# A change to a kernel

A Trainium2 kernel in raw Bass. Each change is traced through the code before it is run; then its result is given, and at the end why.

## The inputs

The reference program's inputs, by name, type and shape:

~~~text
x: float32 [6250, 512]
src: int32 [100000]
dst: int32 [100000]
L0_gnn_eps: float32 []
L0_gnn_W1: float32 [512, 1024]
L0_gnn_b1: float32 [1024]
L0_gnn_g1: float32 [1024]
L0_gnn_be1: float32 [1024]
L0_gnn_W2: float32 [1024, 512]
L0_gnn_b2: float32 [512]
L0_gnn_g2: float32 [512]
L0_gnn_be2: float32 [512]
L1_gnn_W: float32 [512, 512]
L1_gnn_b: float32 [512]
L1_gnn_gamma: float32 [512]
L1_gnn_beta: float32 [512]
~~~

## The kernel

This version passes the check below. Parts that the changes do not touch are left out, as marked.

~~~python
import concourse.bass as bass
from concourse import mybir
from contextlib import ExitStack
F32 = mybir.dt.float32
F32R = mybir.dt.float32r
BF16 = mybir.dt.bfloat16
I16 = mybir.dt.int16
I32 = mybir.dt.int32
ALU = mybir.AluOpType
ACT = mybir.ActivationFunctionType
AX = mybir.AxisListType
BN_EPS = 1e-05
LN_EPS = 1e-05
P = 128
class Shapes:
    def __init__(self, n, d, e, h):
        self.N, self.D, self.E, self.H = n, d, e, h
        self.NT = max(k for k in range(1, P + 1) if n % (2 * k) == 0 and (n // (2 * k)) % 2 == 1)
        self.TILES = n // self.NT
        self.PAIRS = self.TILES // 2
        self.W = 2 * self.NT
        self.STEP_TILES = max(k for k in range(1, 6) if self.TILES % k == 0)
        self.CHUNKS = -(-e // P)
        mean = e / self.TILES
        self.WINDOW = -int(-(mean + 3.5 * mean**0.5 + P - 1) // P)
# ... lines 26 to 33 left out
        self.SPLIT = (8, 2)
# ... lines 35 to 37 left out
    def rows_of_step(self, dram, i):
        step = self.STEP_TILES * self.NT
        return dram[i * step:(i + 1) * step, :].rearrange("(p u) d -> p u d", u=self.STEP_TILES)
    def split_places(self, layer):
        return [2 * k + 1 for k in range(self.SPLIT[layer])]
    def order(self, layer):
        split = self.split_places(layer)
        whole = [p for p in range(self.WINDOW) if p not in split]
        order = whole[:1]
        for k, p in enumerate(whole[1:]):
            order += [p] + split[k:k + 1]
        return order
def sprayed(count):
    most = count // 16 * 16
    return [part for part in ((0, most), (most, count)) if part[0] < part[1]]
class PhaseSemaphores:
    def __init__(self, nc, ctx, label):
        self.nc, self.label, self.sems = nc, label, []
        ctx.callback(self.clear)
    def __call__(self, name):
        self.sems.append(self.nc.alloc_semaphore(f"{self.label}_{name}"))
        return self.sems[-1]
    def clear(self):
        self.nc.clear_and_free_semaphores(self.sems)
        self.nc.all_engine_barrier()
class Setup:
    def __init__(self, nc, z, m, sem, at, room):
        self.nc, self.z, self.m = nc, z, m
        T, R = z.TILES, z.ROW_BLOCKS
        top = at
        def place(name, shape, dt, offset):
            return nc.alloc_sbuf_tensor_at(f"setup_{name}", shape, dt, offset=offset)
        def sb(name, shape, dt=F32, size=4):
            nonlocal at
            for n in shape[1:]:
                size *= n
            at += -(-size // 32) * 32
            assert at - top <= room
            return place(name, shape, dt, at - -(-size // 32) * 32)
# ... lines 77 to 91 left out
        self.first = sb("first", [1, T + 2])
# ... lines 93 to 133 left out
    def sync(self, sp):
        z, m = self.z, self.m
        R = z.ROW_BLOCKS
# ... lines 137 to 139 left out
        def rows(edges, after, a, b):
            return edges[a * P * P + after:b * P * P + after].rearrange("(b p c) -> p b c", p=P, c=P)
# ... lines 142 to 145 left out
        for out, edges, after, landed in ((self.dst_rows, m.dst_d, 0, self.dst_in), (self.src_rows, m.src_d, 0, self.src_in),
                                          (self.next_rows, m.dst_d, 1, self.next_in)):
            sp.dma_start(out[0:tail, R - 1, :], edges[full + after:rest + after].rearrange("(p c) -> p c", c=P)
                         ).then_inc(landed, 16)
            sp.dma_start(out[tail:tail + 1, R - 1, 0:z.E - rest - after], edges[rest + after:z.E][None, :]
                         ).then_inc(landed, 16)
        sp.dma_start(self.next_rows[:, 0:R - 1, :], rows(m.dst_d, 1, 0, R - 1)).then_inc(self.next_in, 16)
        sp.wait_ge(self.src_done, 1)
# ... lines 154 to 170 left out
    def gpsimd(self, pool):
        nc, z, m = self.nc, self.z, self.m
        T, R = z.TILES, z.ROW_BLOCKS
# ... lines 174 to 190 left out
        pool.wait_ge(self.first_staged, 1)
        nc.gpsimd.sem_inc(self.waited, 1)
    def tensor(self, pe):
        nc, z, m = self.nc, self.z, self.m
        T, R = z.TILES, z.ROW_BLOCKS
        def turn(out, rows, b):
            at = b * P if b * P < self.HALF else b * P - self.HALF
            return nc.tensor.transpose(out[b * P >= self.HALF][:, at:at + P], rows[:, b, :], m.ident[:])
# ... lines 199 to 231 left out
    def vector(self, dve):
        nc, z, m = self.nc, self.z, self.m
        T, R = z.TILES, z.ROW_BLOCKS
        step = [0]
        def link(instruction):
            step[0] += 1
            instruction.then_inc(self.dve_step, 1)
            dve.wait_ge(self.dve_step, step[0])
        first, flags = self.first, self.flags
# ... lines 241 to 268 left out
        dve.wait_ge(self.falls_counted, 1)
        link(nc.vector.tensor_tensor(flags[:, 1:2], flags[:, 0:1], self.falls_ps, ALU.add))
        link(nc.vector.tensor_scalar(flags[:, 1:2], flags[:, 1:2], 1.0, None, ALU.min))
        nc.vector.tensor_scalar(flags[:, 3:4], flags[:, 1:2], 4.0 * z.N, None, ALU.mult).then_inc(self.shift_known, 1)
        link(nc.vector.tensor_scalar(flags[:, 2:3], flags[:, 1:2], -1.0, 1.0, ALU.mult, ALU.add))
        nc.vector.tensor_scalar(m.first[:, 0:T], first[:, 1:T + 1], flags[:, 2:3], None, ALU.mult)
        nc.vector.memset(m.first[:, T:], 0)
        for out, base, more in ((m.groups, 1.0, z.ALL_GROUPS - 1.0), (m.rounds, 1.0, z.PAIRS - 1.0),
                                (m.last_place, z.WINDOW - 1.0, -1.0), (m.per_pair, 0.0, float(z.CHUNKS))):
            nc.vector.tensor_scalar(out, flags[:, 1:2], more, base, ALU.mult, ALU.add)
        for n, (a, b) in enumerate(((0, self.HALF), (self.HALF, z.CHUNKS))):
            dve.wait_ge(self.dst_turned, 1)
            nc.vector.tensor_copy(m.dst_t[:, a:b], self.dst_ps[n][:, 0:b - a])
# ... lines 282 to 302 left out
        for S, table in zip(z.SLOTS, m.need):
# ... lines 304 to 315 left out
def gather_phase(nc, z, m, layer):
    KM = z.KH if layer == 0 else z.KD
    OWN_PARTS = 16 * len(sprayed(z.NT))
    SPLIT = z.SPLIT[layer]
    WINDOW = z.WINDOW
    SPLIT_AT, ORDER = z.split_places(layer), z.order(layer)
    WHOLE_AT = [p for p in range(WINDOW) if p not in SPLIT_AT]
    HALVES = KM // 2
    USES = z.PAIRS * z.ALL_GROUPS
    S = z.SLOTS[layer]
    BLOCKS, PART = z.CHUNKS // S, z.CHUNKS % S
    ENDS = -(-S // z.BLOCK)
    CUT = S // 2 // z.BLOCK * z.BLOCK
    STAGED = ((0, CUT), (CUT, S))
    STAGINGS = BLOCKS + (PART > 0)
    assert PART <= CUT and ORDER[-1] in WHOLE_AT
    PER_TILE = WINDOW // 2
    USED_START = PER_TILE + 1
    w_hi, w_lo = (m.w1_hi, m.w1_lo) if layer == 0 else (m.w3_hi, m.w3_lo)
    W_PARTS = z.KD * z.H // z.D if layer == 0 else 1
    table = m.x_d if layer == 0 else m.x1_d
    stats, bn_tmp = (m.stats1, m.bn_tmp1) if layer == 0 else (m.stats3, m.bn_tmp3)
    PRODUCT_AT = ({9: 0, WINDOW: 1}, {6: 2, 12: 3}) if layer == 0 else ({9: 0}, {6: 1})
    with ExitStack() as ctx:
        sb = lambda name, shape, dt=F32: ctx.enter_context(nc.sbuf_tensor(f"{name}_{layer}", shape, dt))
        sem = PhaseSemaphores(nc, ctx, f"gather{layer}")
        two = lambda name: [sem(f"{name}{h}") for h in range(2)]
        if layer == 0:
            ctx.enter_context(nc.sbuf_tensor("more_slots", [P, S - z.W2_SLOTS, z.D], F32))
# ... lines 345 to 364 left out
        landed = sem("landed")
# ... lines 366 to 370 left out
        split_lo = sem("split_lo")
# ... lines 372 to 382 left out
        stats_done = sem("stats_done")
# ... lines 384 to 386 left out
        ended = sem("ended")
# ... lines 388 to 398 left out
        AHEAD = 2 if layer == 0 else 0
        assert SPLIT % 2 == 0
        PRODUCT_BANKS = 1 if layer == 0 else 2
        def prod_ps(b, last):
            return m.bank(4 if b % 2 == 0 or layer == 0 and not last else 0 if layer == 0 else 5)
        def tiles(i, h):
            return 2 * i + h
        def flat(blocks):
            return blocks.rearrange("p k n -> p (k n)")
        def slot(s):
            return ring[:, s * z.D:(s + 1) * z.D]
        def within(engine, value, most, why):
            return nc.s_assert_within(engine.snap(value), 0, most, skip_runtime_bounds_check_because=why)
        def of_use(engine, i, groups, g):
            return within(engine, i * groups + g, USES - 1, "i and g count below the pairs and the groups")
        def first_chunk(engine, tile, g):
            first = engine.value_load(m.first[:, bass.ds(tile, 1)], min_val=0, max_val=z.CHUNKS - WINDOW)
            return within(engine, first + g * z.STRIDE, z.CHUNKS - WINDOW + 1, "first is 0 unless there is but one group")
        def of_chunk(engine, first, place):
            at = within(engine, (first + place) % S * z.D, (S - 1) * z.D, "a slot of the ring")
            return ring[:, bass.ds(at, z.D)]
        def tile_done(v, h):
            return 2 * PER_TILE * v + USED_START + PER_TILE * (h + 1)
        def tile_done_before(v, h):
            return 2 * PER_TILE * v + USED_START + PER_TILE * (h - 1)
        with nc.Block(name=f"gather{layer}") as block:
            @block.sync
            def _(sp):
# ... lines 427 to 430 left out
                def land(r, b, a, e):
                    for s in range(a, e):
                        sp.wait_ge(gathered[s], 16 * (r * (BLOCKS + (s < PART)) + b) + 16)
                        nc.sync.sem_inc(landed, 1)
                def stage(part, b):
                    a, e = STAGED[part]
                    sp.dma_start(staged[:, a:e], m.src_tab[:, bass.ds(b * S + a, e - a)]).then_inc(staged_in[part], 16)
                with sp.Fori(0, rounds) as r:
# ... lines 439 to 442 left out
                    if PART:
                        land(r, BLOCKS, 0, PART)
                        sp.wait_ge(staged_in[1], sp.snap(16 * STAGINGS * r + 16 * BLOCKS))
                        for part in range(2):
                            stage(part, 0)
                for part in range(2):
                    sp.wait_ge(staged_in[part], sp.snap(16 * STAGINGS * rounds))
                    nc.sync.sem_inc(ended, 1)
                if layer == 1:
                    groups = sp.value_load(m.groups, min_val=1, max_val=z.ALL_GROUPS)
                    sp.wait_ge(used, tile_done(groups * z.PAIRS - 1, 1))
                    nc.sync.sem_inc(ended, 1)
                    for b in range(len(m.own[1])):
                        for out, from_ in m.loads_ahead(1, b):
                            sp.dma_start(out, from_).then_inc(m.own_ahead[1][b], 16)
            @block.gpsimd
            def _(pool):
                def gather(s):
                    nc.gpsimd.indirect_dma_start(
                        slot(s), None, table, bass.IndirectOffsetOnAxis(ap=staged[:, s:s + 1], axis=0)
                    ).then_inc(gathered[s], 16)
                def slots_of_block(r, b, most):
                    for part, (from_, to) in enumerate(STAGED):
                        if from_ >= most:
                            break
                        pool.wait_ge(staged_in[part], 16 * STAGINGS * r + 16 * b)
                        nc.gpsimd.sem_inc(waited, 1)
                        for a in range(from_, min(to, most), z.BLOCK):
                            e = min(a + z.BLOCK, to, most)
                            end = pool.value_load(m.need[layer][:, bass.ds(b * ENDS + a // z.BLOCK, 1)], min_val=0,
                                                  max_val=2 * WINDOW * z.ALL_GROUPS)
                            pool.wait_ge(used, (end + 1) // 2 + USED_START + r * (PER_TILE * 2 * z.ALL_GROUPS))
                            nc.gpsimd.sem_inc(waited, 1)
                            for s in range(a, e):
                                gather(s)
# ... lines 478 to 481 left out
                if layer == 0:
                    pool.wait_ge(setup.table_out, 16)
                    pool.wait_ge(setup.vecs_done, 1)
                    pool.wait_ge(setup.control_ready, 1)
                    nc.gpsimd.sem_inc(waited, 1)
                for s in range(CUT, S):
                    gather(s)
# ... lines 489 to 498 left out
            def _(dve):
# ... lines 500 to 512 left out
                def low_weight(n, from_, hi, lo):
                    dve.wait_ge(weights_hi, n)
                    nc.vector.tensor_tensor(flat(lo), from_, flat(hi).bitcast(F32), ALU.subtract
                                            ).then_inc(weights_lo, 1)
                def selection(v, h, tile, first):
                    dve.wait_ge(used, tile_done_before(v, h))
                    base = m.tile_bases[:, bass.ds(tile + 1, 1)]
                    nc.vector.tensor_scalar(local[h][:, 0:WINDOW - 1], m.dst_t[:, bass.ds(first, WINDOW - 1)], base, None,
                                            ALU.subtract).then_inc(local_done[h], 1)
                    nc.vector.tensor_scalar(local[h][:, WINDOW - 1:], m.dst_t[:, bass.ds(first + (WINDOW - 1), 1)], base,
                                            m.shift[:, 0:1], ALU.subtract, ALU.add).then_inc(local_done[h], 1)
                    dve.wait_ge(local_done[h], 2 * v + 2)
                    split_local = local[h][:, 1:2 * SPLIT + 1].rearrange("p (k two) -> p k two", two=2)[:, :, 0:1]
                    nc.vector.tensor_tensor(select_r[h][:], m.column_ps[:, None, :].broadcast_to([P, SPLIT, z.NT]),
                                            split_local.broadcast_to([P, SPLIT, z.NT]), ALU.is_equal
                                            ).then_inc(select_done[h], 1)
                    whole_local = local[h][:, 0:2 * SPLIT].rearrange("p (k two) -> p k two", two=2)[:, :, 0:1]
                    nc.vector.tensor_tensor(select[h][:, 0:SPLIT, :], m.column_ps[:, None, :].broadcast_to([P, SPLIT, z.NT]),
                                            whole_local.broadcast_to([P, SPLIT, z.NT]), ALU.is_equal)
                    rest = WINDOW - 2 * SPLIT
                    nc.vector.tensor_tensor(select[h][:, SPLIT:, :], m.column_ps[:, None, :].broadcast_to([P, rest, z.NT]),
                                            local[h][:, 2 * SPLIT:, None].broadcast_to([P, rest, z.NT]), ALU.is_equal
                                            ).then_inc(select_done[h], 1)
                def counts(v, h):
                    dve.wait_ge(select_done[h], 2 * v + 2)
                    with nc.allow_low_precision(reason="counts up to WINDOW are exact in bfloat16"):
                        nc.vector.tensor_reduce(edge_count[h][:, 0, :],
                                                select_r[h][:].bitcast(F32).rearrange("p k n -> p n k"), AX.X, ALU.add)
                        nc.vector.tensor_reduce(edge_count[h][:, 1, :], select[h][:].rearrange("p k n -> p n k"),
                                                AX.X, ALU.add).then_inc(counted[h], 1)
                def low_rows(v, h, first, a, b):
                    for k in range(min(a, SPLIT), min(b, SPLIT)):
                        dve.wait_ge(split_hi, SPLIT * (2 * v + h) + k + 1)
                        high = high_ps[k % 2] if layer == 0 else rows_hi[:, k, :].bitcast(F32)
                        nc.vector.tensor_tensor(rows_lo[:, k, :], of_chunk(dve, first, SPLIT_AT[k]), high, ALU.subtract
                                                ).then_inc(split_lo, 1)
                def read_sums(reads, tile, h):
                    dve.wait_ge(own_in[h], OWN_PARTS * reads + OWN_PARTS)
                    dve.wait_ge(used, tile_done(reads, 0) if h == 0 else tile_done_before(reads, 1))
                    dve.wait_ge(turned, reads + (2 if h == 0 else 1))
                    if layer == 0:
                        weight = m.self_weight[0:z.NT, :]
                    else:
                        nc.vector.tensor_scalar(lone[h][:], count_ps[0:z.NT, bass.ds(tile, 1)], 0.0, None,
                                                ALU.is_equal).then_inc(lone_done, 1)
                        dve.wait_ge(lone_done, 2 * reads + (2 if h == 0 else 1))
                        weight = lone[h][:]
                    nc.vector.scalar_tensor_tensor(sums[h][:], own[h][:], weight, m.bank(h)[0:z.NT, :], ALU.mult,
                                                   ALU.add).then_inc(sums_done[h], 1)
                def low_part(job):
                    dve.wait_ge(product_done, HALVES * job + 1)
                    for b in range(2):
                        dve.wait_ge(hi_done, 2 * job + b + 1)
                        half = slice(b * z.KD // 2, (b + 1) * z.KD // 2)
                        nc.vector.tensor_tensor(
                            sumsT_lo[:, half, :], turn_ps[:, b, 0:z.W * z.KD // 2].rearrange("p (k n) -> p k n", n=z.W),
                            sumsT_hi[:, half, :].bitcast(F32), ALU.subtract).then_inc(lo_done, 1)
                def statistics(job, pair, a, b):
                    for k in range(a, b):
                        dve.wait_ge(out_done, KM * job + k + 1)
                        from_ = hidden[:, k, :] if layer == 0 else m.h3T[:, k, bass.ds(pair * z.W, z.W)]
                        last = nc.vector.bn_stats(stats[:, k, bass.ds(pair * 6, 6)], from_)
                    return last
# ... lines 576 to 582 left out
                    for n in range(W_PARTS):
                        at = slice(n * z.D, (n + 1) * z.D)
                        nc.vector.tensor_tensor(flat(m.w1_lo[:])[:, at], m.weight_in[:, at],
                                                flat(m.w1_hi[:])[:, at].bitcast(F32), ALU.subtract).then_inc(weights_lo, 1)
                else:
                    dve.wait_ge(counts_zeroed, 1)
                with dve.Fori(0, z.PAIRS) as i:
                    with dve.Fori(0, groups) as g:
                        v = of_use(dve, i, groups, g)
                        pair = dve.snap(before, min_val=0, max_val=z.PAIRS - 1)
                        first = [first_chunk(dve, tiles(i, h), g) for h in range(2)]
                        read_sums(v, tiles(pair, 1), 1)
                        low_rows(v, 0, first[0], 0, 2)
                        low_part(v)
                        if layer == 1:
                            counts(v, 0)
                        low_rows(v, 0, first[0], 2, 5)
                        selection(v, 1, tiles(i, 1), first[1])
                        low_rows(v, 0, first[0], 5, SPLIT)
                        read_sums(v, tiles(i, 0), 0)
                        low_rows(v, 1, first[1], 0, 4)
                        if layer == 1:
                            counts(v, 1)
                        next_pair = within(dve, (v + 1) // groups, z.PAIRS, "v counts below pairs times groups")
                        selection(v + 1, 0, tiles(next_pair, 0),
                                  first_chunk(dve, tiles(next_pair, 0), dve.snap((v + 1) % groups)))
                        low_rows(v, 1, first[1], 4, 6)
                        statistics(v, pair, 0, KM // 2)
                        low_rows(v, 1, first[1], 6, SPLIT)
                        statistics(v, pair, KM // 2, KM).then_inc(stats_done, 1)
                        dve.reg_mov(before, i)
                uses = dve.snap(groups * z.PAIRS)
                read_sums(uses, tiles(z.PAIRS - 1, 1), 1)
                low_part(uses)
                if layer == 0:
                    low_weight(2, m.weight_in[:], m.w2_hi[:], m.w2_lo[:])
                for k in range(KM):
                    statistics(uses, z.PAIRS - 1, k, k + 1).then_inc(last_stats, 1)
                    if k:
                        dve.wait_ge(last_stats, k)
                        nc.vector.bn_aggr(bn_tmp[:, k - 1, 0:2], stats[:, k - 1, :])
                dve.wait_ge(last_stats, KM)
                nc.vector.bn_aggr(bn_tmp[:, KM - 1, 0:2], stats[:, KM - 1, :])
            @block.tensor
            def _(pe):
# ... lines 628 to 636 left out
                def agg(h):
                    return m.bank(h)[0:z.NT, :]
                def clear(out):
                    nc.tensor.matmul(out, m.zeros[:, 0:z.NT], m.ones[:, 0:1], start=True, stop=False,
                                     skip_group_check=True)
                def scatter(i, v, g, tile, h, between):
                    tile_use = pe.snap(2 * v + h)
                    first = first_chunk(pe, tile, g)
                    begin = pe.snap(i * per_pair + first + 1)
                    pe.wait_ge(sums_done[h], v + 1)
                    pe.wait_ge(select_done[h], 2 * v + 2)
                    for n, p in enumerate(ORDER):
                        if n == 2:
                            between()
                        if p in SPLIT_AT:
                            k = SPLIT_AT.index(p)
                            pe.wait_ge(split_lo, SPLIT * tile_use + k + 1 + AHEAD)
                            high = nc.tensor.matmul(agg(h), select_r[h][:, k, :], rows_hi[:, k, :], start=False,
                                                    stop=False, skip_group_check=True)
# ... lines 656 to 659 left out
                        else:
# ... lines 661 to 665 left out
                            place = last_place if p + 1 == WINDOW else p
                            pe.wait_ge(landed, begin + place)
                            whole = nc.tensor.matmul(agg(h), select[h][:, WHOLE_AT.index(p), :], of_chunk(pe, first, place),
                                                     start=False, stop=n + 1 == WINDOW, skip_group_check=True)
# ... lines 670 to 710 left out
                with pe.Fori(0, z.PAIRS) as i:
                    pe.wait_ge(sums_done[0], i * groups + 1)
                    clear(agg(0)[:, 0:1])
                    pe.reg_mov(cleared, 1)
# ... lines 715 to 724 left out
            def _(act):
# ... lines 726 to 735 left out
                act.reg_mov(before, 0)
                def load_own(v, tile, h):
                    act.wait_ge(sums_done[h], v + 1)
                    for a, b in sprayed(z.NT):
                        act.dma_start(own[h][a:b, :], table[bass.ds(tile * z.NT + a, b - a), :]).then_inc(own_in[h], 16)
                def high_part(job):
                    act.wait_ge(turned, job + 2)
                    act.wait_ge(product_done, HALVES * job + 1)
                    for b in range(2):
                        nc.scalar.activation(
                            sumsT_hi[:, b * z.KD // 2:(b + 1) * z.KD // 2, :],
                            turn_ps[:, b, 0:z.W * z.KD // 2].rearrange("p (k n) -> p k n", n=z.W),
                            ACT.Copy).then_inc(hi_done, 1)
                def high_rows(i, v, h, first, a, b):
                    for k in range(min(a, SPLIT), min(b, SPLIT)):
                        act.wait_ge(split_used, SPLIT * (2 * v + h) + k + 1)
                        if layer == 0:
                            act.wait_ge(split_lo, SPLIT * (2 * v + h) + k + 1)
                        act.wait_ge(landed, i * per_pair + first + (SPLIT_AT[k] + 1))
                        high = nc.scalar.activation(rows_hi[:, k, :], of_chunk(act, first, SPLIT_AT[k]), ACT.Copy)
                        if layer == 0:
                            high = nc.scalar.activation(high_ps[k % 2].bitcast(F32R), of_chunk(act, first, SPLIT_AT[k]),
                                                        ACT.Copy)
                        high.then_inc(split_hi, 1)
                def read_product(job, pair, b, last=False):
                    if layer == 0 and b == 0:
                        act.wait_ge(m.hidden_stored, 16 * job + 16)
                        act.wait_ge(stats_done, job + 1)
                    act.wait_ge(product_done, HALVES * job + b + 2)
                    for o in (2 * b, 2 * b + 1):
                        from_ = prod_ps(b, last)[:, (o % 2) * z.W:(o % 2 + 1) * z.W]
                        if layer == 0:
                            nc.scalar.activation(hidden[:, o, :], from_, ACT.Identity,
                                                 bias=m.b1[:, o:o + 1]).then_inc(out_done, 1)
                        else:
                            nc.scalar.activation(m.h3T[:, o, bass.ds(pair * z.W, z.W)], from_, ACT.Relu,
                                                 bias=m.b3[:, o:o + 1]).then_inc(out_done, 1)
                    act.wait_ge(out_done, KM * job + 2 * b + 2)
                    nc.scalar.sem_inc(product_out, 1)
                    if layer == 0 and b == HALVES - 1 and not last:
                        act.dma_start(m.hidden_d[bass.ds(pair * P, P), :], hidden.rearrange("p k n -> p (k n)")
                                      ).then_inc(m.hidden_stored, 16)
# ... lines 778 to 782 left out
                else:
                    for k in range(z.KD):
                        act.dma_start(w3_in[:, k * z.D:(k + 1) * z.D], m.w3_d[k * P:(k + 1) * P, :]
                                      ).then_inc(weights_in, 16)
                    act.wait_ge(weight_turned, 1)
                    nc.scalar.activation(flat(m.w3_hi[:]), flat(w3_ps), ACT.Copy).then_inc(weights_hi, 1)
                with act.Fori(0, z.PAIRS) as i:
                    with act.Fori(0, groups) as g:
                        v = of_use(act, i, groups, g)
                        pair = act.snap(before, min_val=0, max_val=z.PAIRS - 1)
                        first = [first_chunk(act, tiles(i, h), g) for h in range(2)]
                        high_rows(i, v, 0, first[0], 0, 2)
                        high_part(v)
                        load_own(v, tiles(i, 0), 0)
                        load_own(v, tiles(i, 1), 1)
                        high_rows(i, v, 0, first[0], 2, 6)
                        read_product(v, pair, 0)
                        high_rows(i, v, 0, first[0], 6, SPLIT)
                        high_rows(i, v, 1, first[1], 0, 2)
                        read_product(v, pair, 1)
                        if layer == 0:
                            high_rows(i, v, 1, first[1], 2, 5)
                            read_product(v, pair, 2)
                            high_rows(i, v, 1, first[1], 5, SPLIT)
                            read_product(v, pair, 3)
                        act.reg_mov(before, i)
                uses = act.snap(groups * z.PAIRS)
                if layer == 0:
                    act.wait_ge(weights_in, 16 * z.KH)
                    act.wait_ge(used, tile_done(uses - 1, 0))
                    nc.scalar.activation(flat(m.w2_hi[:]), m.weight_in[:], ACT.Copy).then_inc(weights_hi, 1)
                high_part(uses)
# ... lines 815 to 831 left out
def hidden_phase(nc, z, m):
    KK = z.KH // 2
    UNITS = 1 + z.PAIRS // 2
    assert z.PAIRS % 4 == 1 and z.KD == 4
    with ExitStack() as ctx:
        sb = lambda name, shape, dt=F32: ctx.enter_context(nc.sbuf_tensor(name, shape, dt))
# ... lines 838 to 851 left out
        stats_done = sem("stats_done")
        bn_dve, bn_act = sem("bn_dve"), sem("bn_act")
        def out_ps(b, o, pairs):
            return m.bank(4 * b + o)[:, 0:pairs * z.W]
        def columns(u):
            return bass.ds((2 * u - 2) * z.W, 2 * z.W)
        last_columns = slice((z.PAIRS - 1) * z.W, z.PAIRS * z.W)
        with nc.Block(name="hidden") as block:
            @block.sync
            def _(sp):
                def load(u, f):
                    sp.dma_start(act_f[f][:].rearrange("p a k n -> p a (k n)"),
                                 m.hidden_d[bass.ds((2 * u - 2) * P, 2 * P), f * KK * z.W:(f + 1) * KK * z.W]
                                 .rearrange("(a p) c -> p a c", p=P)).then_inc(loaded[f], 16)
# ... lines 866 to 877 left out
            def _(act):
# ... lines 879 to 881 left out
                def rectify(u, f):
                    act.wait_ge(loaded[f], 16 * u)
                    for k in range(KK):
                        last = nc.scalar.activation(act_f[f][:, :, k, :], act_f[f][:, :, k, :], ACT.Relu,
                                                    scale=scale[:, f * KK + k:f * KK + k + 1],
                                                    bias=bias[:, f * KK + k:f * KK + k + 1])
                    last.then_inc(rectified[f], 1)
                def high_part(u, f):
                    act.wait_ge(rectified[f], u + 1)
                    if f == 0:
                        act.wait_ge(used, u)
                    else:
                        act.wait_ge(product_done, z.KD * u)
                    nc.scalar.activation(act_hi[f][:], act_f[f][:], ACT.Copy).then_inc(hi_done[f], 1)
                def first(f):
                    for k in range(KK):
                        last = nc.scalar.activation(m.hidden[:, f * KK + k, :], m.hidden[:, f * KK + k, :], ACT.Relu,
                                                    scale=scale[:, f * KK + k:f * KK + k + 1],
                                                    bias=bias[:, f * KK + k:f * KK + k + 1])
                    last.then_inc(rectified[f], 1)
                    act.wait_ge(rectified[f], 1)
                    nc.scalar.activation(act_hi[f][:, 0, :, :], m.hidden[:, f * KK:(f + 1) * KK, :], ACT.Copy
                                         ).then_inc(hi_done[f], 1)
                def read_out(u, b, pairs, to):
                    for o in range(z.KD):
                        act.wait_ge(product_done, z.KD * u + o + 1)
                        nc.scalar.activation(m.h2T[:, o, to], out_ps(b, o, pairs), ACT.Identity,
                                             bias=m.b2[:, o:o + 1]).then_inc(out_done, 1)
                    act.wait_ge(out_done, z.KD * u + z.KD)
                    nc.scalar.sem_inc(product_out[b], 1)
                def prepare_around(u, read):
                    rectify(u, 0)
                    high_part(u, 0)
                    rectify(u, 1)
                    read()
                    high_part(u, 1)
# ... lines 918 to 927 left out
            def _(dve):
                batch_norm_constants(nc, z, m, bn_dve, bn_act, dve, None, m.g1, m.be1, scale, bias, z.KH, m.bn_tmp1)
                def low_part(u, f):
                    dve.wait_ge(hi_done[f], u + 1)
                    nc.vector.tensor_tensor(act_lo[f][:], act_f[f][:], act_hi[f][:].bitcast(F32), ALU.subtract
                                            ).then_inc(lo_done[f], 1)
                def first(f):
                    dve.wait_ge(hi_done[f], 1)
                    nc.vector.tensor_tensor(act_lo[f][:, 0, :, :], m.hidden[:, f * KK:(f + 1) * KK, :],
                                            act_hi[f][:, 0, :, :].bitcast(F32), ALU.subtract).then_inc(lo_done[f], 1)
                def statistics(u, o):
                    dve.wait_ge(out_done, z.KD * u + o + 1)
                    for a in range(2):
                        pair = 2 * u - 2 + a
                        last = nc.vector.bn_stats(m.stats2[:, o, bass.ds(pair * 6, 6)],
                                                  m.h2T[:, o, bass.ds(pair * z.W, z.W)])
                    return last
# ... lines 945 to 956 left out
                for o in range(z.KD):
                    statistics(UNITS - 1, o).then_inc(stats_done, 1)
                    if o:
                        dve.wait_ge(stats_done, o)
                        nc.vector.bn_aggr(m.bn_tmp2[:, o - 1, 0:2], m.stats2[:, o - 1, :])
                dve.wait_ge(stats_done, z.KD)
                nc.vector.bn_aggr(m.bn_tmp2[:, z.KD - 1, 0:2], m.stats2[:, z.KD - 1, :])
            @block.tensor
            def _(pe):
                def half(u, b, f, pairs):
                    pe.wait_ge(lo_done[f], u + 1)
                    for o in range(z.KD):
# ... lines 969 to 979 left out
                    return last
                def unit(u, b, n, pairs):
                    pe.wait_ge(product_out[b], n + 1)
                    half(u, b, 0, pairs).then_inc(used, 1)
                    half(u, b, 1, pairs)
                unit(0, 0, 0, 1)
# ... lines 986 to 988 left out
def rows_phase(nc, z, m, layer):
# ... lines 990 to 992 left out
    times = 2.0 if layer == 0 else 1.0
    U = z.STEP_TILES
    STEPS = z.TILES // U
    SW = U * z.NT
    PARTS = 16 * len(sprayed(z.NT))
    BANKS = 8
    RING = 8
    N_ACT = U - 2
    LAST = STEPS - 1
    assert RING <= STEPS and z.D % 2 == 0
    with ExitStack() as ctx:
        sb = lambda name, shape, dt=F32: ctx.enter_context(nc.sbuf_tensor(f"{name}_r{layer}", shape, dt))
        sem = PhaseSemaphores(nc, ctx, f"rows{layer}")
        normed = [sb(f"normed{b}", [P, z.KD, SW]) for b in range(2)]
        AHEAD = len(m.own[layer])
# ... lines 1008 to 1031 left out
        with nc.Block(name=f"rows{layer}") as block:
            @block.sync
            def _(sp):
                def load(i):
                    for p, q in sprayed(z.NT):
                        sp.dma_start(rows[i % RING][p:q, :, :], rows_of(table, i)[p:q, :, :]).then_inc(own_in[i], 16)
                def store(i, tiles):
                    for p, q in sprayed(z.NT):
                        sp.dma_start(rows_of(out_d, i)[p:q, tiles, :], rows[i % RING][p:q, tiles, :]
                                     ).then_inc(stored[i], 16)
# ... lines 1042 to 1058 left out
            def _(act):
                batch_norm_constants(nc, z, m, bn_dve, bn_act, None, act, gamma, beta, scale, bias, z.KD, tmp)
                def features(i):
                    for k in range(z.KD):
                        last = nc.scalar.activation(normed[i % 2][:, k, :], featT[:, k, i * SW:(i + 1) * SW],
                                                    ACT.Relu if layer == 0 else ACT.Identity,
                                                    scale=scale[:, k:k + 1], bias=bias[:, k:k + 1])
                    last.then_inc(normed_done, 1)
                def norms(i, tiles):
                    act.wait_ge(offset_done, i + 1)
                    for u in tiles:
                        nc.scalar.activation(rows[i % RING][:, u, :], rows[i % RING][:, u, :], ACT.Identity,
                                             scale=inverse[i % 2][:, u:u + 1], bias=offset[i % 2][:, u:u + 1]
                                             ).then_inc(norm_act, 1)
# ... lines 1073 to 1090 left out
                def link(instruction):
                    step[0] += 1
                    instruction.then_inc(pool_step, 1)
                    pool.wait_ge(pool_step, step[0])
                def moments(i):
                    b = i % 2
                    pool.wait_ge(six_done, U * (i + 1))
                    if i >= 2:
                        pool.wait_ge(offset_done, i - 1)
                    nc.gpsimd.sem_inc(waited, 1)
                    nc.gpsimd.tensor_tensor(both[b][:], six[b][:, :, 1], six[b][:, :, 4], ALU.add)
                    link(nc.gpsimd.tensor_tensor(apart[:], six[b][:, :, 1], six[b][:, :, 4], ALU.subtract))
                    link(nc.gpsimd.tensor_tensor(square[:], apart[:], apart[:], ALU.mult))
                    link(nc.gpsimd.tensor_tensor(apart[:], six[b][:, :, 2], six[b][:, :, 5], ALU.add))
                    link(nc.gpsimd.tensor_scalar(square[:], square[:], z.D / 4.0, None, ALU.mult))
                    nc.gpsimd.tensor_tensor(spread[b][:], square[:], apart[:], ALU.add).then_inc(spread_done, 1)
                def norms(i, tiles):
                    pool.wait_ge(offset_done, i + 1)
                    nc.gpsimd.sem_inc(waited, 1)
                    for u in tiles:
                        last = nc.gpsimd.tensor_scalar(rows[i % RING][:, u, :], rows[i % RING][:, u, :],
                                                       inverse[i % 2][:, u:u + 1], offset[i % 2][:, u:u + 1], ALU.mult,
                                                       ALU.add)
                    last.then_inc(norm_pool, 1)
# ... lines 1115 to 1119 left out
            def _(pe):
                for i in range(STEPS):
                    for u in range(U):
                        pe.wait_ge(normed_done, i + 1)
                        n = i * U + u
                        if n >= BANKS:
                            pe.wait_ge(y_done, n - BANKS + 1)
                        for k in range(z.KD):
                            last = nc.tensor.transpose(m.bank(n % BANKS)[0:z.NT, k * P:(k + 1) * P],
                                                       normed[i % 2][:, k, :].rearrange("p (n u) -> p u n", u=U)[:, u, :],
                                                       m.ident[:])
                        last.then_inc(turned, 1)
# ... lines 1132 to 1148 left out
                def sums(i, u):
                    n = i * U + u
                    dve.wait_ge(turned, n + 1)
                    nc.vector.scalar_tensor_tensor(rows[i % RING][:, u, :], rows[i % RING][:, u, :], times,
                                                   m.bank(n % BANKS)[0:z.NT, 0:z.D], ALU.mult, ALU.add).then_inc(y_done, 1)
                def moments(i, u):
                    dve.wait_ge(y_done, i * U + u + 1)
                    nc.vector.bn_stats(six[i % 2][:, u, :], rows[i % RING][:, u, :]).then_inc(six_done, 1)
                def mean_variance(i, u):
                    dve.wait_ge(six_done, i * U + u + 1)
                    last = nc.vector.bn_aggr(mean_var[:, u, :], six[i % 2][:, u, :])
                    if u == U - 1:
                        last.then_inc(aggr_done, 1)
# ... lines 1162 to 1183 left out
def gnn_kernel(nc, x, src, dst, eps, w1, b1, g1, be1, w2, b2, g2, be2, w3, b3, g3, be3, out):
# ... lines 1185 to 1188 left out
    m.src_tab = nc.dram_tensor("src_tab", (P, z.CHUNKS + z.SLOTS[0]), I32, kind="Internal").ap()
    m.hidden_d = nc.dram_tensor("hidden_d", (z.PAIRS * P, z.KH * z.W), F32, kind="Internal").ap()
    m.x1_d = nc.dram_tensor("x1_d", (z.N, z.D), F32, kind="Internal").ap()
    with ExitStack() as ctx:
        def sb(name, shape, dt=F32, side="left", scope=ctx):
            return scope.enter_context(nc.sbuf_tensor(name, shape, dt, side=side))
        psum = ctx.enter_context(nc.psum_tensor("psum", [P, 8, 512], F32))
        m.hidden_stored = nc.alloc_semaphore("hidden_stored")
# ... lines 1197 to 1203 left out
        m.first = sb("first", [1, z.TILES + 1], I32)
        control = sb("control", [1, 4], I32)
        m.groups, m.rounds, m.last_place, m.per_pair = (control[:, n:n + 1] for n in range(4))
# ... lines 1207 to 1219 left out
        m.own_ahead = [[nc.alloc_semaphore(f"own_ahead{layer}_{b}") for b in range(n)] for layer, n in enumerate((2, 4))]
# ... lines 1221 to 1256 left out
_INS = ["x", "src", "dst", "L0_gnn_eps", "L0_gnn_W1", "L0_gnn_b1", "L0_gnn_g1", "L0_gnn_be1", "L0_gnn_W2",
        "L0_gnn_b2", "L0_gnn_g2", "L0_gnn_be2", "L1_gnn_W", "L1_gnn_b", "L1_gnn_gamma", "L1_gnn_beta"]
def kernel(**inputs):
# ... lines 1260 to 1264 left out
    for name in _INS:
# ... lines 1266 to 1268 left out
        args.append(nc.dram_tensor(f"{name}_in", a.shape, mybir.dt.from_np(a.dtype), kind="ExternalInput").ap())
    args.append(nc.dram_tensor("rows_out", arrays["x_in"].shape, F32, kind="ExternalOutput").ap())
# ... lines 1271 to 1273 left out
~~~

## The check

Each version is built for the chip and then run in the instruction-level simulator with its race detector on. The run must end, and the outputs must be finite and agree with the reference within bounds. A version can fail by a data race, a semaphore race, a deadlock, NaN or inf, wrong values, a read of memory that it has not written, or a refusal by the build. The simulator fills memory that was never written with NaN and refuses most reads of bytes that still belong to an earlier tile.

## Change 1, to the kernel above

~~~diff
--- before.py
+++ after.py
@@ -335,7 +335,10 @@
     W_PARTS = z.KD * z.H // z.D if layer == 0 else 1
     table = m.x_d if layer == 0 else m.x1_d
     stats, bn_tmp = (m.stats1, m.bn_tmp1) if layer == 0 else (m.stats3, m.bn_tmp3)
-    PRODUCT_AT = ({9: 0, WINDOW: 1}, {6: 2, 12: 3}) if layer == 0 else ({9: 0}, {6: 1})
+    TURN_AT = 5
+    PRODUCT_AT = ({14: 0}, {2: 1, 8: 2, 14: 3}) if layer == 0 else ({12: 0}, {2: 1})
+    EARLY = 4 if layer == 0 else 2
+    assert EARLY <= SPLIT
     with ExitStack() as ctx:
         sb = lambda name, shape, dt=F32: ctx.enter_context(nc.sbuf_tensor(f"{name}_{layer}", shape, dt))
         sem = PhaseSemaphores(nc, ctx, f"gather{layer}")
@@ -586,30 +589,47 @@
                                                 flat(m.w1_hi[:])[:, at].bitcast(F32), ALU.subtract).then_inc(weights_lo, 1)
                 else:
                     dve.wait_ge(counts_zeroed, 1)
+                first0 = dve.alloc_register(f"dve_first{layer}")
+                dve.reg_mov(first0, first_chunk(dve, 0, 0))
+                low_rows(0, 0, dve.snap(first0, min_val=0, max_val=z.CHUNKS - WINDOW + 1), 0, EARLY)
                 with dve.Fori(0, z.PAIRS) as i:
                     with dve.Fori(0, groups) as g:
                         v = of_use(dve, i, groups, g)
                         pair = dve.snap(before, min_val=0, max_val=z.PAIRS - 1)
-                        first = [first_chunk(dve, tiles(i, h), g) for h in range(2)]
+                        first = dve.snap(first0, min_val=0, max_val=z.CHUNKS - WINDOW + 1)
+                        next_pair = within(dve, (v + 1) // groups, z.PAIRS, "v counts below pairs times groups")
                         read_sums(v, tiles(pair, 1), 1)
-                        low_rows(v, 0, first[0], 0, 2)
-                        low_part(v)
-                        if layer == 1:
+                        second = first_chunk(dve, tiles(i, 1), g)
+                        if layer == 0:
+                            low_rows(v, 0, first, 4, 6)
+                            low_part(v)
+                            low_rows(v, 0, first, 6, SPLIT)
+                            selection(v, 1, tiles(i, 1), second)
+                            low_rows(v, 1, second, 0, 3)
+                            read_sums(v, tiles(i, 0), 0)
+                            low_rows(v, 1, second, 3, 5)
+                        else:
                             counts(v, 0)
-                        low_rows(v, 0, first[0], 2, 5)
-                        selection(v, 1, tiles(i, 1), first[1])
-                        low_rows(v, 0, first[0], 5, SPLIT)
-                        read_sums(v, tiles(i, 0), 0)
-                        low_rows(v, 1, first[1], 0, 4)
-                        if layer == 1:
+                            low_part(v)
+                            selection(v, 1, tiles(i, 1), second)
+                            low_rows(v, 1, second, 0, SPLIT)
+                            read_sums(v, tiles(i, 0), 0)
                             counts(v, 1)
-                        next_pair = within(dve, (v + 1) // groups, z.PAIRS, "v counts below pairs times groups")
-                        selection(v + 1, 0, tiles(next_pair, 0),
-                                  first_chunk(dve, tiles(next_pair, 0), dve.snap((v + 1) % groups)))
-                        low_rows(v, 1, first[1], 4, 6)
-                        statistics(v, pair, 0, KM // 2)
-                        low_rows(v, 1, first[1], 6, SPLIT)
-                        statistics(v, pair, KM // 2, KM).then_inc(stats_done, 1)
+                        following = first_chunk(dve, tiles(next_pair, 0), dve.snap((v + 1) % groups))
+                        selection(v + 1, 0, tiles(next_pair, 0), following)
+                        if layer == 0:
+                            statistics(v, pair, 0, 2)
+                            low_rows(v, 1, second, 5, 7)
+                            statistics(v, pair, 2, 4)
+                            low_rows(v, 1, second, 7, SPLIT)
+                            low_rows(v + 1, 0, following, 0, 2)
+                            statistics(v, pair, 4, 6)
+                            low_rows(v + 1, 0, following, 2, EARLY)
+                            statistics(v, pair, 6, KM).then_inc(stats_done, 1)
+                        else:
+                            low_rows(v + 1, 0, following, 0, EARLY)
+                            statistics(v, pair, 0, KM).then_inc(stats_done, 1)
+                        dve.reg_mov(first0, following)
                         dve.reg_mov(before, i)
                 uses = dve.snap(groups * z.PAIRS)
                 read_sums(uses, tiles(z.PAIRS - 1, 1), 1)
@@ -646,7 +666,7 @@
                     pe.wait_ge(sums_done[h], v + 1)
                     pe.wait_ge(select_done[h], 2 * v + 2)
                     for n, p in enumerate(ORDER):
-                        if n == 2:
+                        if n == TURN_AT:
                             between()
                         if p in SPLIT_AT:
                             k = SPLIT_AT.index(p)
@@ -746,12 +766,12 @@
                             sumsT_hi[:, b * z.KD // 2:(b + 1) * z.KD // 2, :],
                             turn_ps[:, b, 0:z.W * z.KD // 2].rearrange("p (k n) -> p k n", n=z.W),
                             ACT.Copy).then_inc(hi_done, 1)
-                def high_rows(i, v, h, first, a, b):
+                def high_rows(begin, v, h, first, a, b):
                     for k in range(min(a, SPLIT), min(b, SPLIT)):
                         act.wait_ge(split_used, SPLIT * (2 * v + h) + k + 1)
                         if layer == 0:
                             act.wait_ge(split_lo, SPLIT * (2 * v + h) + k + 1)
-                        act.wait_ge(landed, i * per_pair + first + (SPLIT_AT[k] + 1))
+                        act.wait_ge(landed, begin + (SPLIT_AT[k] + 1))
                         high = nc.scalar.activation(rows_hi[:, k, :], of_chunk(act, first, SPLIT_AT[k]), ACT.Copy)
                         if layer == 0:
                             high = nc.scalar.activation(high_ps[k % 2].bitcast(F32R), of_chunk(act, first, SPLIT_AT[k]),
@@ -786,25 +806,49 @@
                                       ).then_inc(weights_in, 16)
                     act.wait_ge(weight_turned, 1)
                     nc.scalar.activation(flat(m.w3_hi[:]), flat(w3_ps), ACT.Copy).then_inc(weights_hi, 1)
+                first0, begin0 = act.alloc_register(f"act_first{layer}"), act.alloc_register(f"act_begin{layer}")
+                act.reg_mov(first0, first_chunk(act, 0, 0))
+                act.reg_mov(begin0, first0)
+                MOST = z.CHUNKS - WINDOW + 1
+                high_rows(act.snap(begin0, min_val=0, max_val=MOST), 0, 0, act.snap(first0, min_val=0, max_val=MOST), 0, EARLY)
                 with act.Fori(0, z.PAIRS) as i:
                     with act.Fori(0, groups) as g:
                         v = of_use(act, i, groups, g)
                         pair = act.snap(before, min_val=0, max_val=z.PAIRS - 1)
-                        first = [first_chunk(act, tiles(i, h), g) for h in range(2)]
-                        high_rows(i, v, 0, first[0], 0, 2)
+                        first = act.snap(first0, min_val=0, max_val=MOST)
+                        begin = act.snap(begin0, min_val=0, max_val=z.PAIRS * z.CHUNKS)
+                        if layer == 0:
+                            high_rows(begin, v, 0, first, 4, 6)
+                        load_own(v, tiles(i, 0), 0)
+                        second = first_chunk(act, tiles(i, 1), g)
+                        begin1 = within(act, i * per_pair + second, z.PAIRS * z.CHUNKS, "chunks landed")
                         high_part(v)
-                        load_own(v, tiles(i, 0), 0)
-                        load_own(v, tiles(i, 1), 1)
-                        high_rows(i, v, 0, first[0], 2, 6)
-                        read_product(v, pair, 0)
-                        high_rows(i, v, 0, first[0], 6, SPLIT)
-                        high_rows(i, v, 1, first[1], 0, 2)
-                        read_product(v, pair, 1)
                         if layer == 0:
-                            high_rows(i, v, 1, first[1], 2, 5)
+                            high_rows(begin, v, 0, first, 6, SPLIT)
+                            high_rows(begin1, v, 1, second, 0, 3)
+                            read_product(v, pair, 0)
+                            high_rows(begin1, v, 1, second, 3, 5)
+                            load_own(v, tiles(i, 1), 1)
+                            read_product(v, pair, 1)
+                            high_rows(begin1, v, 1, second, 5, 7)
+                        else:
+                            high_rows(begin1, v, 1, second, 0, SPLIT)
+                            load_own(v, tiles(i, 1), 1)
+                            read_product(v, pair, 0)
+                        next_pair = within(act, (v + 1) // groups, z.PAIRS, "v counts below pairs times groups")
+                        following = first_chunk(act, tiles(next_pair, 0), act.snap((v + 1) % groups))
+                        round_of = within(act, next_pair % z.PAIRS, z.PAIRS - 1, "a remainder")
+                        following_begin = within(act, round_of * per_pair + following, z.PAIRS * z.CHUNKS, "chunks landed")
+                        if layer == 0:
                             read_product(v, pair, 2)
-                            high_rows(i, v, 1, first[1], 5, SPLIT)
+                            high_rows(begin1, v, 1, second, 7, SPLIT)
+                            high_rows(following_begin, v + 1, 0, following, 0, EARLY)
                             read_product(v, pair, 3)
+                        else:
+                            read_product(v, pair, 1)
+                            high_rows(following_begin, v + 1, 0, following, 0, EARLY)
+                        act.reg_mov(first0, following)
+                        act.reg_mov(begin0, following_begin)
                         act.reg_mov(before, i)
                 uses = act.snap(groups * z.PAIRS)
                 if layer == 0:
~~~

### Trace

**Step 1. The diff, in order.**
- Constants: `TURN_AT = 5` replaces the literal 2. `PRODUCT_AT` gets new trip places. `EARLY` is 4 in layer 0 and 2 in layer 1.
- DVE loop: register `first0`; `low_rows(0, 0, ..., 0, EARLY)` before the loop; rows of tile (v+1, 0) read at the end of trip v. `low_part`, `counts`, `selection`, `statistics` are reordered. Touches `rows_lo`, `high_ps`, `ring`, `split_hi`, `split_lo`.
- PE: `between()` moves from n = 2 to n = 5.
- ACT: `high_rows` takes `begin`; same look-ahead, with `first0` and `begin0`; second `load_own` moves later. Touches `rows_hi`, `high_ps`, `ring`, `landed`, `split_used`, `own_in`.

**Step 2. Constants and order.** Layer 0 has SPLIT = 8, so the places are 1,3,...,15. `ORDER` begins 0,2,1,4,3,6,5,8,7,..., so split k is met at n = 2k+2. `read_product(..., 3)` with KM = KH gives 8 outputs, so HALVES = 4. The keys 14, 2, 8, 14 cover products 0 to 3. Layer 1 has HALVES = 2 and keys 12 and 2. How `scatter` looks the keys up is left out.

**Step 3. Does layer 0 deadlock in a middle trip?** With AHEAD = 2, ACT's high k waits for low k-2.
- Start: highs and lows 0..3 of (v,0) were done in trip v-1. DVE runs `read_sums(v, ..., 1)` and lows 4,5; ACT runs highs 4,5, where high 4 needs low 2, already done.
- PE needs only k = 0,1 before n = 5. Then `between()` raises `turned`, ACT's `high_part` runs, and DVE's `low_part` follows. ACT's highs 6,7 need lows 4,5, done. Product 0 at key 14 needs `lo_done`, done.
- Tile 1: high 2 needs low 0, which DVE issues before `read_sums(v, ..., 0)`. Highs 3,4 need lows 1,2, also before it. `read_product` 0 precedes them. Highs 5,6 need lows 3,4, after tile (v,0) ends.
- `statistics(0,2)` needs product 0 read, and `statistics(2,4)` product 1, both before ACT's highs 5,6. High 7 needs low 5. Next highs 2,3 need next lows 0,1, which come before `statistics(4,6)`. That needs product 2, read before high 7. Product 3 is read before `statistics(6, KM)` can block anything.
No cycle appears among these waits.

**Step 4. Layer 1 order.** Highs of (v,1) wait for `split_used` of k = 0,1 in (v,0), at n = 2,4. DVE's `low_part` follows `counts(v, 0)`. Does the earlier `counts` overwrite `edge_count[0]` still read by PE? `read_sums(v, ..., 0)` reads `count_ps` after `tile_done(reads, 0)`, so the count product must precede that value, and `read_sums(v, ..., 1)` has already awaited the end of (v-1,1). The exact PE line is left out; the protocol fits.

**Step 5. Loads of own rows.** `load_own(v, ..., 1)` now stands after highs 3,4 (layer 0) or 0,1 (layer 1). Its reader is `read_sums(v+1, ..., 1)`, in the next trip, and its wait is `sums_done[1] >= v+1`, raised at the trip's start. `load_own(v, ..., 0)` still serves `read_sums(v, ..., 0)`.

**Step 6. Landing of the following rows.** For an ordinary v, `following_begin + place + 1` names chunks of the next tile. PE can finish tile (v,1) without those rows, because product 2 is read before them and product 3 needs only product 2 out. Thus `used` can advance and gathers can go on. A chunk stays protected until its last tile counts it in `used`.

**Step 7. The last trip.** Take groups = 1, rounds = 1, per_pair = 0. With v = PAIRS-1, `next_pair` = PAIRS, and tile index TILES reads `m.first[:, T:]`, which is 0. So `following` = 0, `round_of` = 0, `following_begin` = 0. ACT and DVE then read ring slots 1,3,5,7 (layer 0) or 1,3 (layer 1), although no tile (USES, 0) exists. `landed >= 2` and so on have long been true. `split_used >= 8*2*USES + k + 1` is met once PE has used split k of the last tile. So these reads finish, and their products are never consumed. Values are not harmed.

**Step 8. Who may write those slots then?** `used` counts tiles through PE; it does not count these extra reads. So anything released by the last tile's `used` is unordered with them. Late gathers first: ACT awaited `landed` for place 15 of the last tile, so gathers to low slots are ordered unless PART ends just there.

**Step 9. Layer 0, after the loop.** ACT runs `act.wait_ge(used, tile_done(uses - 1, 0))` and writes `m.w2_hi`. Why would that write await a tile's end? Layer 0 allocates `more_slots` with `S - z.W2_SLOTS` slots, so the first part of the ring's storage is the W2 storage. `w2_hi` holds KH = 8 blocks of D columns, eight slots' worth. The ACT write is ordered after DVE's extra lows 0 and 1 (highs 2 and 3 await them through `split_lo`), but not after lows 2 and 3, which read slots 5 and 7. No wait on `split_lo` or `stats_done` stands between them. Where `ring` starts and whether `w2_hi` is the part under slots 5 and 7 is in left-out lines. DVE itself writes `w2_lo` later, after `weights_hi`.

**Step 10. Layer 1, at the end.** SP waits `used >= tile_done(groups * z.PAIRS - 1, 1)` and then starts `m.loads_ahead(1, b)` into `m.own[1]`. That wait for the last use makes sense if those buffers take the ring's or other gather storage. DVE's extra lows read slots 1 and 3 after ACT's `read_product(v, pair, 1)`, with nothing ordering them before the SP loads. Placement is again left out.

**Step 11. Operands and remaining checks.** `act.reg_mov(begin0, first0)` copies a register. The new reads go through `of_chunk` as before, SBUF on ACT and DVE, with one PSUM input `high_ps` on DVE. `rows_lo` reuse is guarded by high's `split_used` wait followed by `split_hi`. The pre-loop highs rely on initial increments that are left out.

**Step 12. Weighing.** The steady loop closes on order and counts. The weak spot is the invented tile after the last: its ring reads are not covered by `used`, while two printed writers, `w2_hi` on ACT and the SP loads ahead, are released by `used` alone. The Trainium skill's overview page says that engines run in parallel and synchronise only through semaphores, so neither pair is ordered by position. The forecast is a data race at the end of a gather phase, first met in layer 0 if `w2_hi` lies under slots 5 and 7; a pass remains possible if the hidden placement keeps these bytes apart.

Verdict before the run: it fails with a data race (chance of passing: 40 in 100).

### Result

The version failed with a data race.

~~~text
RaceCondition: Single-core race (core 0)
WRITE(w2_hi_49) without proper synchronization with prior op READ(ring_51) which is DVE instruction #1013, but this WRITE is only synchronized with DVE instructions through #1010.
Prior Instruction I-1321 : DVE TensorTensor out=[dt.float32r@rows_lo_0_set+1024:[[4096, 128], [1, 512]]] in=[dt.float32@ring_51_set:R[DVE_tmp_1330][[17408, 128], [1, 512]], dt.float32@psum_set+2560:[[4096, 128], [1, 512]]] op=AluOpType.subtract  update:S[gather0_split_lo]++1
Current Instruction I-2865 : ACT Activation wait:S[gather0_used]>=R[Activation_tmp_2862] out=[dt.float32r@w2_hi_49_set:[[4096, 128], [1, 4096]]] in=[dt.float32@weight_in_set:[[4096, 128], [1, 4096]], 0, 1, 0] func=ActivationFunctionType.Copy  update:S[gather0_weights_hi]++1
~~~

## Trying a fix

Step 9 found this fault: `rows_lo_0_set+1024` and `psum_set+2560` mark DVE #1013 as extra low 2 on slot 5; #1010 is low 1, before two `bn_stats`. `w2_hi_49` must await the final `split_lo`; so must the SP loads of Step 10.

~~~diff
--- before.py
+++ after.py
@@ -455,4 +455,5 @@
                     groups = sp.value_load(m.groups, min_val=1, max_val=z.ALL_GROUPS)
                     sp.wait_ge(used, tile_done(groups * z.PAIRS - 1, 1))
+                    sp.wait_ge(split_lo, 2 * SPLIT * groups * z.PAIRS + (EARLY + AHEAD))
                     nc.sync.sem_inc(ended, 1)
                     for b in range(len(m.own[1])):
@@ -855,4 +856,5 @@
                     act.wait_ge(weights_in, 16 * z.KH)
                     act.wait_ge(used, tile_done(uses - 1, 0))
+                    act.wait_ge(split_lo, 2 * SPLIT * uses + (EARLY + AHEAD))
                     nc.scalar.activation(flat(m.w2_hi[:]), m.weight_in[:], ACT.Copy).then_inc(weights_hi, 1)
                 high_part(uses)
~~~

Each trip adds 2 * SPLIT to `split_lo`, the lines before the loop add EARLY, and the initial count is likely AHEAD, so both targets are the exact final count. Each extra low follows its high through `split_hi`, so ACT's reads are covered too. No new wait closes a cycle, since nothing behind it feeds those lows. The risk is a second fault in the unrun rest, such as late gathers in layer 1 or a left-out writer; a pass is likelier. Chance of passing: 77 in 100.

The patched version failed with a data race.

~~~text
RaceCondition: Single-core race (core 0)
READ(ring1) without proper synchronization with prior op WRITE(ring1) that updates gather1_gathered1 to 640, but this READ only waited on gather1_gathered1 >= 624 since its last clear or decrement (272 increments before that are not counted). The prior op is SDMA packets on SWDGE queue 0 (qPoolDynamic) engines 0,1,2,3,4,5,6,7,8,9,10,11,12,13,14,15 (#1563 on engine 0).
Prior Instruction I-5178 :  PL DMACopy out=[dt.float32@ring1_set+512:[[10240, 128], [1, 512]]] in=[dt.float32@x1_d_set:[[512, 6250], [1, 512]], dt.int32@staged1_set+1:[[20, 128], [1, 1]], R[Pool_last_index_5176]] queue=qPoolDynamic mode=Copy oob_is_err=True cce_op=AluOpType.bypass single_packet=False ant_dge_precooked=False  update:S[gather1_gathered1]+=16
[cut]
~~~

### A second try, on top of the first

The first fault is gone and another, hidden by it, shows in layer 1. `gather1_gathered1` at 640 is the 40th gather of `ring1` slot 1 (offset 512; 10240 / 512 = 20 slots); the read waited only for 624, the 39th. The reader's line is cut, but it is likely ACT's extra high 0. Step 8 left this exception open. `m.first[:, T:]` is 0, so `following_begin` is 0 and `landed >= 2` is stale, while the late part rewrites slot 1. ACT itself awaits only places 1 and 3 of the last tile. The look-ahead of change 1 made these ring reads. The invented tile needs a window at `z.CHUNKS - z.WINDOW`, whose slots no later chunk takes; `round_of` is also kept in the last round rather than wrapping to 0.

~~~diff
--- before.py
+++ after.py
@@ -273,5 +273,5 @@
         link(nc.vector.tensor_scalar(flags[:, 2:3], flags[:, 1:2], -1.0, 1.0, ALU.mult, ALU.add))
         nc.vector.tensor_scalar(m.first[:, 0:T], first[:, 1:T + 1], flags[:, 2:3], None, ALU.mult)
-        nc.vector.memset(m.first[:, T:], 0)
+        nc.vector.tensor_scalar(m.first[:, T:], flags[:, 1:2], 0.0, float(z.CHUNKS - z.WINDOW), ALU.mult, ALU.add)
         for out, base, more in ((m.groups, 1.0, z.ALL_GROUPS - 1.0), (m.rounds, 1.0, z.PAIRS - 1.0),
                                 (m.last_place, z.WINDOW - 1.0, -1.0), (m.per_pair, 0.0, float(z.CHUNKS))):
@@ -839,5 +839,6 @@
                         next_pair = within(act, (v + 1) // groups, z.PAIRS, "v counts below pairs times groups")
                         following = first_chunk(act, tiles(next_pair, 0), act.snap((v + 1) % groups))
-                        round_of = within(act, next_pair % z.PAIRS, z.PAIRS - 1, "a remainder")
+                        round_of = within(act, (next_pair + 1) * (z.PAIRS - 1) // z.PAIRS, z.PAIRS - 1,
+                                          "the next pair, or the last one after the last")
                         following_begin = within(act, round_of * per_pair + following, z.PAIRS * z.CHUNKS, "chunks landed")
                         if layer == 0:
~~~

Each extra high now waits for the landing of the very chunk it reads, and the lows follow through `split_hi`. The new expression gives n for pairs below PAIRS and PAIRS - 1 for PAIRS, so `landed` never has to pass its total. PE ends the last tile without these reads, so no cycle forms. The risks are a left-out reader of `m.first` at T, or another reuse at the end of layer 1; a pass is likelier. Chance of passing: 77 in 100.

The patched version passed the check.

The pass confirms the two last-trip edits together with the first try's waits. No hunk was tested alone, so the SP wait for layer 1's loads is not proven needed, and the patched version was not run on a chip. The patch cures both faults and keeps the look-ahead. The first try's initial `split_lo` count, AHEAD, rested on left-out lines.

## Why change 1 failed

The rule for the first fault, that engines synchronise only through semaphores, is in the Trainium skill's overview page. A write into reused ring storage has to await every reader, and `used` counts only PE's tiles. In the kernel before the change DVE read no rows ahead, and PE awaited every low before `used`.

The second fault has the mirror rule: a wait on `landed` orders a read only after the chunks it counts. It has to reach the last gather into the slot that is not itself held back until after the read. Before the change each wait named the chunk of a real tile that was then read.

By the printed code the stale low feeds only the invented tile, so likely only the checker objects; PE's epilogue is left out.

The trace in hindsight. Step 9 decided the first fault, and the result settles its doubt about placement: `w2_hi` does overlap the bytes read. Step 7 misnames a count: `USES` is `z.PAIRS * z.ALL_GROUPS`, and with groups = 1 the missing tile is (PAIRS, 0), so its `USES` should read `uses`.

Step 8 asked the right question of the late gathers but reasoned from place 15, which is layer 0's last split. In layer 1 SPLIT is 2, so ACT's last split is at place 3, and far more late gathers escape its waits. The second run met one of them, slot 1's last gather, in `PART`: it lies behind place 15 too, so it is the exception that Step 8 left open. The line of its reader is cut, so that the reader is an extra high of ACT is inferred from the slot, the count and the pass of the second try.

Step 10's possible fault, the SP loads of layer 1, was not run to a failure, and the placement it needs is not printed. In the patched version the loads wait for these reads: `2 * SPLIT * groups * z.PAIRS + (EARLY + AHEAD)`, with AHEAD = 0 there, is the count of all lows. Steps 4, 6, 9 and 10 rested partly on left-out PE lines or placements.

To carry over. When a loop is changed to read ahead for the next trip, follow its last trip in every layer: find which addresses the read for the missing trip takes, whether its wait covers every write to them that is not held back until after the read, and whether the semaphore that releases that memory counts this read.
